# A change to a kernel

A Trainium2 kernel in raw Bass for eight cores. Each change is traced through the code before it is run; then its result is given, and at the end why.

## The inputs

From the reference program:

~~~python
kernel_name = 'mk_seq_postln_d1_jaxref_1024_fc5a3f'
def setup_inputs(seed: int = 0):
    np.random.seed(seed)
    _w = jnp.asarray
    def _L0_attn_setup():
        import jax, jax.numpy as jnp
        import numpy as np
        NUM_HEADS = 16
        key = jax.random.key(seed)
        ks = jax.random.split(key, 9)
        B, L, D = (8, 1024, 1024)
        H, dk, dv = (NUM_HEADS, 64, 64)
        s = 0.02
        return {'x': jax.random.normal(ks[0], (B, L, D), dtype=jnp.float32), 'Wq': jax.random.normal(ks[1], (D, H * dk), dtype=jnp.float32) * s, 'bq': jax.random.normal(ks[2], (H * dk,), dtype=jnp.float32) * s, 'Wk': jax.random.normal(ks[3], (D, H * dk), dtype=jnp.float32) * s, 'bk': jax.random.normal(ks[4], (H * dk,), dtype=jnp.float32) * s, 'Wv': jax.random.normal(ks[5], (D, H * dv), dtype=jnp.float32) * s, 'bv': jax.random.normal(ks[6], (H * dv,), dtype=jnp.float32) * s, 'Wo': jax.random.normal(ks[7], (H * dv, D), dtype=jnp.float32) * s, 'bo': jax.random.normal(ks[8], (D,), dtype=jnp.float32) * s}
    _L0_attn_in = _L0_attn_setup()
    def _L0_ffn_setup():
        import jax, jax.numpy as jnp
        import numpy as np
        EPS = 1e-05
        def _quantize(W):
            gamma = jnp.mean(jnp.abs(W))
            return jnp.clip(jnp.round(W / (gamma + EPS)), -1.0, 1.0)
        key = jax.random.key(seed)
        k_x, k_w1, k_b1, k_w2, k_b2 = jax.random.split(key, 5)
        n_embd = 1024
        d_ff = 4 * n_embd
        B, S = (4, 4096)
        bound1 = 1.0 / np.sqrt(n_embd)
        bound2 = 1.0 / np.sqrt(d_ff)
        x = jax.random.normal(k_x, (B, S, n_embd), dtype=jnp.float32)
        W1 = jax.random.uniform(k_w1, (d_ff, n_embd), jnp.float32, -bound1, bound1)
        b1 = jax.random.uniform(k_b1, (d_ff,), jnp.float32, -bound1, bound1)
        W2 = jax.random.uniform(k_w2, (n_embd, d_ff), jnp.float32, -bound2, bound2)
        b2 = jax.random.uniform(k_b2, (n_embd,), jnp.float32, -bound2, bound2)
        return {'x': x, 'W1': W1, 'b1': b1, 'W2': W2, 'b2': b2}
    _L0_ffn_in = _L0_ffn_setup()
    _d = {
        "L0_attn_x": _L0_attn_in["x"],
        "L0_attn_Wq": _L0_attn_in["Wq"],
        "L0_attn_bq": _L0_attn_in["bq"],
        "L0_attn_Wk": _L0_attn_in["Wk"],
        "L0_attn_bk": _L0_attn_in["bk"],
        "L0_attn_Wv": _L0_attn_in["Wv"],
        "L0_attn_bv": _L0_attn_in["bv"],
        "L0_attn_Wo": _L0_attn_in["Wo"],
        "L0_attn_bo": _L0_attn_in["bo"],
        "L0_ffn_W1": _L0_ffn_in["W1"],
        "L0_ffn_b1": _L0_ffn_in["b1"],
        "L0_ffn_W2": _L0_ffn_in["W2"],
        "L0_ffn_b2": _L0_ffn_in["b2"],
    }
    _x0 = _d["L0_attn_x"]
    _d["L0_attn_x"] = jax.random.normal(jax.random.fold_in(jax.random.key(seed), 1), (2, 8192, 1024), dtype=_x0.dtype)
    del _x0
    return _d
~~~

## The kernel

This version passes the check below. Parts that the changes do not touch are left out, as marked.

~~~python
import numpy as np
import concourse.bass as bass
import concourse.mybir as mybir
from concourse.bass_utils import run_bass_kernel_spmd
from contextlib import ExitStack
F32 = mybir.dt.float32
BF16 = mybir.dt.bfloat16
AF = mybir.ActivationFunctionType
ALU = mybir.AluOpType
AX = mybir.AxisListType
AP = bass.AP
NB = 4
NP = 16
STEPS = 32
QSTEPS = 64
PIECES = 2
BATCH = 4
HSTEPS = NP * STEPS
TOTAL = NB * HSTEPS
DRAIN = 3
PTR = 8
QR = 3
WR = 6
CR = 3
O_AT = 25
SOFT_SCALE = float(2.0 ** -10)
LN_EPS = 1e-5
QN = 4096 * 1024
RECS = 2
NORMS = RECS + 3
NORM_LAG = 3
LN_GAP = 13
def slots_of(group):
    return 64 if group[0] == "f2" else 16
def ffn_groups(h):
    return ([("o", h, t) for t in range(4)] + [("f1", h, i) for i in range(16)]
            + [("f2", h, i) for i in range(4)])
PRO = ([("k", 0, m) for m in range(4)] + [("q", 0, 0)] + [("v", 0, f) for f in range(4)])
HEADS = [[("q", 0, m) for m in range(1, 4)] + [("k", h, m) for h in range(1, 4) for m in range(4)]
         + [("v", h, f) for h in range(1, 4) for f in range(4)]
         + [("q", h, m) for h in range(1, 4) for m in range(4)]] + [ffn_groups(h) for h in range(3)]
ATT = [g for head in HEADS for g in head]
TAIL = ffn_groups(3)
GROUPS = PRO + ATT + TAIL
GIDX = {g: i for i, g in enumerate(GROUPS)}
NPRO, NATT = len(PRO), len(PRO) + len(ATT)
def value_step(p, g):
    if g < 6:
        r = (4, 4, 6, 6, 7, 7)[g]
    elif g == STEPS - 1:
        r = g + 2
    else:
        r = g + 3 if (g + 2) % BATCH == 1 else g + 2
    return STEPS * p + r
def sum_step(p, b):
    return STEPS * p + BATCH * b + BATCH + 1
assert all(value_step(0, g) < g + PTR for g in range(STEPS))
assert all(sum_step(0, g // BATCH) < g + PTR for g in range(STEPS))
VALUES = {}
for unit in range(NB * NP * STEPS):
    VALUES.setdefault(value_step(unit // STEPS, unit % STEPS), []).append((unit // STEPS, unit % STEPS))
SUMS = {sum_step(p, b): (p, b) for p in range(NB * NP) for b in range(STEPS // BATCH)}
def value_count(p, g):
    return STEPS * p + g + 1
def is_switch(group, k):
    return k % 8 == 4 if group[0] == "f2" else k == 8
def plan():
    at = {}
# ... lines 69 to 96 left out
FILL_AT = plan()
FILL = [0] * (TOTAL + DRAIN)
# ... lines 99 to 101 left out
ENDS = {FILL_AT[G][-1]: G for G in range(NPRO, NATT)}
def bank(G):
    if G < NPRO:
        return G % 3, G - 3
    if G < NATT:
        return 0, (G - 1 if G > NPRO else 6)
    i = G - NATT
    return i % 3, (G - 3 if i >= 3 else G - 1 if i == 0 else -1)
def side_plan():
    ends = set(ENDS)
    norm, prep = {}, {}
    def is_free(s, long):
        return not (s in norm or s in ends or s - 1 in ends or s + 1 in ends
                    or s % STEPS in (1, 2) or long and s % STEPS == 0)
    for p in range(NB * NP - 1):
        s = STEPS * (p + 1) + 4
        for k in range(NORMS):
            while not is_free(s, False):
                s += 1
            norm[s] = (p, k)
            s += 1
    s = 6
    for i in range(128):
        if i in (32, 64):
            s += 14
        while not is_free(s, i >= 64) or i >= 64 and s + 1 in norm:
            s += 1
        prep[s] = i
        s += 4 if i < 64 else 3
    return norm, prep
NORM, PREP = side_plan()
NORMED = {p: s for s, (p, k) in NORM.items() if k == NORMS - 1}
assert all(NORMED[NP * h - 1] < HSTEPS * h + O_AT for h in range(1, NB))
THR_AT = {s: i // 32 for s, i in PREP.items() if i in (31, 63)}
PREP_AT = {i: s for s, i in PREP.items()}
def chunk_group(c):
    h, i = c // 48, c % 48
    if i < 16:
        return GIDX["f1", h, i], True
    return GIDX["f2", h, (i - 16) // 8], (i - 16) % 8 == 7
def chunk_inc(c):
    return sum(1 for k in range(c + 1) if not chunk_group(k)[1])
CHUNK_INC = [chunk_inc(c) for c in range(48 * NB)]
STAGED = [g for g in PRO + ATT if g[0] == "q" or (g[0] in "kv" and g[1] >= 1)]
SIDX = {g: i for i, g in enumerate(STAGED)}
def staged_count(n, ring):
    return sum(32 if STAGED[k][0] == "q" else 16 for k in range(n + 1) if k % ring == n % ring)
SR = 3
KV_AT = 11
def build_nc():
    nc = bass.Bass("TRN2", target_bir_lowering=False)
    def dram(name, shape, dtype=F32, kind="ExternalInput"):
        return nc.dram_tensor(name, shape, dtype, kind=kind)
    xh = dram("x", [2048, 1024])
    xth = dram("xT", [NB, 128, 4096])
    wh = {k: dram(n, [128, 8192]) for k, n in (("q", "Wq"), ("k", "Wk"), ("v", "Wv"), ("o", "Wo"))}
# ... lines 158 to 160 left out
    yh = dram("y", [2048, 1024], kind="ExternalOutput")
    wq1h = dram("wq1", [16, 128, 2048], BF16, "Internal")
    wq2h = dram("wq2", [16, 128, 2048], BF16, "Internal")
    qsh = dram("qs", [NB, 64, 8192], BF16, "Internal")
    ksh = dram("ks", [NB, 128, 4096], BF16, "Internal")
    vsh = dram("vs", [NB, 128, 4096], BF16, "Internal")
    gscrh = dram("gscr", [256], F32, "Internal")
    off = [16512]
    def alloc(name, shape, dtype):
        at = off[0]
        nbytes = shape[-1] * (2 if dtype == BF16 else 4)
        off[0] = at + ((nbytes + 31) // 32) * 32
        assert off[0] <= 229344, f"sbuf overflow at {name}: {off[0]}"
        return nc.alloc_sbuf_tensor_at(name, shape, dtype, offset=at)
    K = alloc("K", [128, 4096], BF16)
    V = alloc("V", [128, 4096], BF16)
    ones = alloc("ones", [128, 32], BF16)
    Q = alloc("Q", [128, QR * 1024], BF16)
    PT = alloc("PT", [128, PTR * 1024], BF16)
# ... lines 180 to 184 left out
    x1 = alloc("x1", [128, 4096], F32)
    bo_bc = alloc("bo_bc", [128, 1024], F32)
    b2_bc = alloc("b2_bc", [128, 1024], F32)
    stg = alloc("stg", [128, SR * 1024], BF16)
    Wch = alloc("Wch", [128, CR * 1024], F32)
    tq = alloc("tq", [128, 1024], BF16)
    qout = alloc("qout", [128, 2048], BF16)
    b1c = alloc("b1c", [128, 32], F32)
    bvc = alloc("bvc", [128, 8], F32)
    gcol = alloc("gcol", [128, 64], F32)
    gacc = alloc("gacc", [128, 2], F32)
    grow = alloc("grow", [128, 128], F32)
    gsum = alloc("gsum", [128, 2], F32)
    thr = alloc("thr", [128, 4], F32)
    stats = alloc("stats", [128, 12], F32)
    mv = alloc("mv", [128, 8], F32)
    rstd = alloc("rstd", [128, 4], F32)
    vareps = alloc("vareps", [128, 1], F32)
    mhalf = alloc("mhalf", [128, 1], F32)
    warm = alloc("warm", [1, 16], F32)
    A0 = off[0]
    W = {"k": alloc("Wk_sb", [128, 8192], BF16), "v": alloc("Wv_sb", [128, 8192], BF16)}
    C0 = off[0]
    W["q"] = alloc("Wq_sb", [128, 8192], BF16)
    xT = [alloc(f"xT{i}", [128, 4096], BF16) for i in range(3)]
# ... lines 210 to 212 left out
    Wo = alloc("Wo_sb", [128, 8192], BF16)
# ... lines 214 to 219 left out
    with ExitStack() as es:
        E = es.enter_context
        psS = E(nc.psum_tensor("psS", [128, 2048], F32))
        psO = E(nc.psum_tensor("psO", [128, 1024], F32))
        psF = E(nc.psum_tensor("psF", [128, 1024], F32))
        def sem(name):
            return E(nc.semaphore(name))
        sW = {k: sem(f"sW{k}") for k in "kqvo"}
        sXT = [sem(f"sXT{i}") for i in range(3)]
        sBias, sBias2 = sem("sBias"), sem("sBias2")
        sStg = [sem(f"sStg{i}") for i in range(SR)]
        sQ = [sem(f"sQ{i}") for i in range(QR)]
        sK = [sem(f"sK{i}") for i in range(4)]
        sV = [sem(f"sV{i}") for i in range(4)]
        sRing = [sem(f"sRing{i}") for i in range(WR)]
        sWch = [sem(f"sWch{i}") for i in range(CR)]
        sQw = [sem(f"sQw{i}") for i in range(2)]
        sGs, sGr = sem("sGs"), sem("sGr")
        sX1 = [sem(f"sX1{i}") for i in range(4)]
        sY = [sem(f"sY{i}") for i in range(4)]
        sX1T = [sem(f"sX1T{i}") for i in range(2)]
        pS, pV, pF, pW, pX = sem("pS"), sem("pV"), sem("pF"), sem("pW"), sem("pX")
        pU = sem("pU")
        aExp = sem("aExp")
        vInit, vEv, vO, vRec, vMul = sem("vInit"), sem("vEv"), sem("vO"), sem("vRec"), sem("vMul")
        vHalf, vSwap, vSum = sem("vHalf"), sem("vSwap"), sem("vSum")
        vPrep, vGacc, vX1bf, vLn1, vY = sem("vPrep"), sem("vGacc"), sem("vX1bf"), sem("vLn1"), sem("vY")
# ... lines 247 to 249 left out
        def out_banks(G):
            i = bank(G)[0]
            if i == 0:
                return psF[:, 0:512], psF[:, 512:1024]
            at = (i - 1) * 1024
            return psS[:, at:at + 512], psS[:, at + 512:at + 1024]
        @blk.gpsimd
        def _(e):
            def load_xt(h):
                e.dma_start(xT[h % 3][:, :], AP(xth, h * 524288, [[4096, 128], [1, 4096]])
                            ).then_inc(sXT[h % 3], 16)
            def load_w(k):
                e.dma_start(W[k][:, :], wh[k].ap()[:, :]).then_inc(sW[k], 16)
            e.memset(mhalf[:, :], -0.5).then_inc(gInit, 1)
            load_xt(0)
# ... lines 265 to 269 left out
            def load_x1(h, t):
                if h > 0:
                    e.wait_ge(sY[t], 16 * h)
                e.dma_start(x1[:, t * 1024:t * 1024 + 1024],
                            AP(xh, (h * 512 + t * 128) * 1024, [[1024, 128], [1, 1024]])).then_inc(sX1[t], 16)
            def add_bo(h, t):
                e.wait_ge(sX1[t], 16 * (h + 1))
                e.tensor_tensor(x1[:, t * 1024:t * 1024 + 1024], x1[:, t * 1024:t * 1024 + 1024],
                                bo_bc[:, :], ALU.add).then_inc(gBo, 1)
            def add_b2(h, t):
                e.wait_ge(vLn1, 4 * h + t + 1)
                e.tensor_tensor(x1[:, t * 1024:t * 1024 + 1024], x1[:, t * 1024:t * 1024 + 1024],
                                b2_bc[:, :], ALU.add).then_inc(gB2, 1)
            def inverse_std(t):
                inverse[0] += 1
                e.wait_ge(vMv, inverse[0])
                if inverse[0] > 1:
                    e.wait_ge(gRstd, inverse[0] - 1)
                e.tensor_scalar(vareps[:, :], mv[:, 2 * t + 1:2 * t + 2], LN_EPS, None, ALU.add).then_inc(gVar, 1)
                e.wait_ge(gVar, inverse[0])
                e.tensor_tensor(rstd[:, t:t + 1], vareps[:, :], mhalf[:, :], ALU.pow).then_inc(gRstd, 1)
# ... lines 291 to 293 left out
            for s in range(TOTAL):
# ... lines 295 to 297 left out
                    inverse_std(GROUPS[ENDS[s]][2] - 1)
                    inverse_std(GROUPS[ENDS[s]][2])
                if s in ENDS:
                    kind, h, i = GROUPS[ENDS[s]]
                    if (kind, h, i) == ("q", 0, 3):
                        e.wait_ge(pF, ENDS[s] + 1)
                        load_xt(3)
                    if (kind, h, i) == ("k", 3, 3):
                        e.wait_ge(pF, ENDS[s] + 1)
                        e.dma_start(Wo[:, :], wh["o"].ap()[:, :]).then_inc(sW["o"], 16)
                        for t in range(4):
                            load_x1(0, t)
                        for t in range(4):
                            add_bo(0, t)
                    if kind == "o":
                        add_b2(h, i)
# ... lines 314 to 324 left out
        def _(e):
            e.dma_start(bk_bc[:, :], AP(bkh, 0, [[0, 128], [1, 1024]])).then_inc(sBias, 16)
            e.dma_start(bq_bc[:, :], AP(bqh, 0, [[0, 128], [1, 1024]])).then_inc(sBias, 16)
            e.dma_start(bvc[:, :], bvh.ap()[:, :]).then_inc(sBias, 16)
            e.dma_start(b1c[:, :], b1h.ap()[:, :]).then_inc(sBias, 16)
            def store_stage(G):
                kind, h, m = GROUPS[G]
                e.wait_ge(vEv, 2 * G + 2)
                n = SIDX[kind, h, m]
                at = (n % SR) * 1024
# ... lines 335 to 345 left out
            def load_q(p):
                h, j = p // 8, p % 8
                n = SIDX["q", h, j // 2]
                e.wait_ge(sStg[n % SR], staged_count(n, SR))
                if p >= QR:
                    e.wait_ge(pS, QSTEPS * (p - QR + 1))
                for par in range(2):
                    e.dma_start(Q[64 * par:64 * par + 64, (p % QR) * 1024:(p % QR) * 1024 + 1024],
                                AP(qsh, h * 524288 + j * 1024, [[8192, 64], [1, 1024]])).then_inc(sQ[p % QR], 16)
            def load_kv(h, m):
                p = NP * h - 1
# ... lines 357 to 362 left out
                e.dma_start(K[:, m * 1024:m * 1024 + 1024],
                            AP(ksh, h * 524288 + m * 1024, [[4096, 128], [1, 1024]])).then_inc(sK[m], 16)
                e.wait_ge(pV, value_count(p, 8 * m + 7))
                e.dma_start(AP(V, m * 128, [[4096, 128], [512, 8], [1, 128]]),
                            AP(vsh, h * 524288 + m * 128, [[4096, 128], [512, 8], [1, 128]])).then_inc(sV[m], 16)
            def load_chunk(c):
                if c >= WR:
                    G, ends = chunk_group(c - WR)
                    if ends:
                        e.wait_ge(pF, G + 1)
                    else:
                        e.wait_ge(pW, CHUNK_INC[c - WR])
                else:
                    e.wait_ge(pF, GIDX["q", 3, 3] + 1)
                i = c % 48
                if i < 16:
                    e.dma_start(ring[c % WR][:, :], AP(wq1h, i * 262144, [[2048, 128], [1, 2048]])
                                ).then_inc(sRing[c % WR], 16)
                else:
                    e.dma_start(ring[c % WR][:, :], AP(wq2h, (i % 16) * 262144, [[2048, 128], [1, 2048]])
                                ).then_inc(sRing[c % WR], 16)
            def prep_load(i):
                if i >= CR:
                    e.wait_ge(vPrep, i - CR + 1)
                src = w1h if i % 64 < 32 else w2h
                e.dma_start(Wch[:, (i % CR) * 1024:(i % CR) * 1024 + 1024],
                            AP(src, (i % 32 // 2) * 262144 + (i % 2) * 1024, [[2048, 128], [1, 1024]])
                            ).then_inc(sWch[i % CR], 16)
            def prep_store(i):
                e.wait_ge(vPrep, i + 1)
                dst = wq1h if i % 64 < 32 else wq2h
                e.dma_start(AP(dst, (i % 32 // 2) * 262144 + (i % 2) * 1024, [[2048, 128], [1, 1024]]),
                            qout[:, (i % 2) * 1024:(i % 2) * 1024 + 1024]).then_inc(sQw[i % 2], 16)
            def threshold(w):
                e.wait_ge(vGacc, w + 1)
                e.dma_start(AP(gscrh, 128 * w, [[1, 128], [1, 1]]), gacc[:, w:w + 1]).then_inc(sGs, 16)
                e.wait_ge(sGs, 16 * (w + 1))
                e.dma_start(grow[:, :], AP(gscrh, 128 * w, [[0, 128], [1, 128]])).then_inc(sGr, 16)
            def transpose_x1(h, t):
                e.wait_ge(vX1bf, 4 * h + t + 1)
                e.dma_start_transpose(AP(x1T, t * 128, [[4096, 128], [512, 8], [1, 128]]),
                                      x1bf[t % 2][:, :]).then_inc(sX1T[t % 2], 16)
            def store_y(h, t):
                e.wait_ge(vY, 4 * h + t + 1)
                e.dma_start(AP(yh, (h * 512 + t * 128) * 1024, [[1024, 128], [1, 1024]]),
                            x1[:, t * 1024:t * 1024 + 1024]).then_inc(sY[t], 16)
# ... lines 409 to 411 left out
            e.wait_ge(pS, 1)
            e.dma_start(bo_bc[:, :], AP(boh, 0, [[0, 128], [1, 1024]])).then_inc(sBias2, 16)
            e.dma_start(b2_bc[:, :], AP(b2h, 0, [[0, 128], [1, 1024]])).then_inc(sBias2, 16)
            for i in range(CR):
                prep_load(i)
            chunk = 0
            for s in range(TOTAL):
                if s in ENDS:
                    G = ENDS[s]
# ... lines 421 to 428 left out
                if s in PREP:
                    i = PREP[s]
                    if i + CR < 128:
                        prep_load(i + CR)
                    if i >= 64:
                        prep_store(i)
                if s in THR_AT:
                    threshold(THR_AT[s])
                if s % QSTEPS == 20 and 2 <= s // QSTEPS + 1 < NB * 8:
                    load_q(s // QSTEPS + 1)
                if (s - KV_AT) % 8 == 0 and KV_AT <= (s + STEPS) % HSTEPS < KV_AT + STEPS:
                    h = (s + STEPS) // HSTEPS
                    if 1 <= h < NB:
                        load_kv(h, ((s + STEPS) % HSTEPS - KV_AT) // 8)
                while chunk < 48 * NB:
# ... lines 444 to 448 left out
                        last = FILL_AT[G][15 if i < 16 else (i - 16) % 8 * 8 + 7]
                    else:
                        last = ENDS_OF["q", 3, 3]
                    if max(last, PREP_AT[65 + 2 * min(chunk, 31)]) > s:
                        break
                    if chunk < 48:
                        e.wait_ge(sQw[0], 16 * min(chunk + 1, 32))
                        e.wait_ge(sQw[1], 16 * min(chunk + 1, 32))
                    load_chunk(chunk)
                    chunk += 1
            for t in range(4):
                transpose_x1(NB - 1, t)
            while chunk < 48 * NB:
                load_chunk(chunk)
# ... lines 463 to 468 left out
        def _(e):
            def group_wait(G, second):
                prev = bank(G)[1]
                if prev >= 0:
                    e.wait_ge(vEv, 2 * prev + 1 + second)
            def proj_operands(G, tile, kc, lo, hi):
                kind, h, i = GROUPS[G]
                w, x = W[kind], xT[h % 3]
                if kind == "v":
                    at = kc * 1024 + (2 * i + tile) * 128
                    return w[lo:hi, at:at + 128], x[lo:hi, kc * 512:kc * 512 + 512]
                at = kc * 1024 + tile * 512
                return x[lo:hi, kc * 512 + i * 128:kc * 512 + i * 128 + 128], w[lo:hi, at:at + 512]
            def out_operands(G, tile, m, lo, hi):
                t, at = GROUPS[G][2], m * 1024 + tile * 512
                return A2[lo:hi, m * 512 + t * 128:m * 512 + t * 128 + 128], Wo[lo:hi, at:at + 512]
            def ffn1_operands(G, tile, kc, lo, hi):
                _, h, i = GROUPS[G]
                at = tile * 1024 + kc * 128
                return ring[(48 * h + i) % WR][lo:hi, at:at + 128], x1T[lo:hi, kc * 512:kc * 512 + 512]
            def ffn2_operands(G, tile, oc, lo, hi):
                _, h, i = GROUPS[G]
                c = 48 * h + 16 + 8 * i + oc // 4
                at = oc * 512 + (i // 2 * 2 + tile) * 128
                return hT[lo:hi, at:at + 128], ring[c % WR][lo:hi, (oc % 4) * 512:(oc % 4) * 512 + 512]
            OPERANDS = {"k": proj_operands, "q": proj_operands, "v": proj_operands, "o": out_operands,
                        "f1": ffn1_operands, "f2": ffn2_operands}
            def group_inputs(G):
                kind, h, i = GROUPS[G]
                if kind in "kqv" and (i == 0 or G == NPRO):
                    e.wait_ge(sXT[h % 3], 16 * (h // 3 + 1))
                    e.wait_ge(sW[kind], 16)
                if kind == "o":
                    if i == 0:
                        e.wait_ge(sW["o"], 16)
                    e.wait_ge(vMul, NP * h + 4 * i + 4)
                if kind == "f1":
                    if i == 0:
                        e.wait_ge(sX1T[0], 32 * (h + 1))
                        e.wait_ge(sX1T[1], 32 * (h + 1))
                    c = 48 * h + i
                    e.wait_ge(sRing[c % WR], 16 * (c // WR + 1))
                if kind == "f2" and i == 0:
                    e.wait_ge(vEv, 2 * G)
            def chunk_input(G, oc):
                _, h, i = GROUPS[G]
                c = 48 * h + 16 + 8 * i + oc // 4
                e.wait_ge(sRing[c % WR], 16 * (c // WR + 1))
            switches = [0]
            def filler_slots(G):
                kind = GROUPS[G][0]
                n = slots_of(GROUPS[G])
                X, Y = out_banks(G)
                def pair(kc, outs):
                    w = 128 // PIECES
                    for c in range(PIECES):
                        for upper in range(2):
                            tile, out = outs[upper]
                            lo = 64 * upper
                            st, mv_ = OPERANDS[kind](G, tile, kc, lo, lo + 64)
                            last = e.matmul(out[w * c:w * c + w, :], st[:, w * c:w * c + w], mv_,
                                            start=(k == 0), stop=(k == n - 1), tile_position=(lo, w * c))
                    return last
                group_inputs(G)
                for k in range(n):
                    if kind == "f2":
                        c, u = k // 8, k % 8
                        kc, side = 4 * c + u % 4, (u // 4 + c) % 2
                        if u == 0:
                            chunk_input(G, kc)
                    else:
                        kc, side = k % 8, k // 8
                    if is_switch(GROUPS[G], k):
                        e.wait_ge(pX, switches[0])
                    if k == 0:
                        group_wait(G, 1)
                    last = pair(kc, ((0, X), (1, Y)) if side == 0 else ((1, Y), (0, X)))
                    if k == n - 1:
                        last.then_inc(pF, 1)
                    elif is_switch(GROUPS[G], k + 1):
                        switches[0] += 1
                        last.then_inc(pX, 1)
                    elif kind == "f2" and k % 8 == 7:
                        last.then_inc(pW, 1)
                    yield
            def whole_group(G):
                kind = GROUPS[G][0]
                n = slots_of(GROUPS[G]) // 2
                X, Y = out_banks(G)
                group_inputs(G)
                for kc in range(n):
                    if kind == "f2" and kc % 4 == 0:
                        chunk_input(G, kc)
                    for tile, out in enumerate((X, Y)):
                        if kc == 0:
                            group_wait(G, tile)
                        st, mv_ = OPERANDS[kind](G, tile, kc, 0, 128)
                        mm = e.matmul(out, st, mv_, start=(kc == 0), stop=(kc == n - 1))
                    if kc == n - 1:
                        mm.then_inc(pF, 1)
                    elif kind == "f2" and kc % 4 == 3:
                        mm.then_inc(pW, 1)
            def filler():
                for G in range(NPRO, NATT):
                    yield from filler_slots(G)
            def scores(s):
                p, g = s // STEPS, s % STEPS
                h, pq = p // NP, s // QSTEPS
                if s % QSTEPS == 0:
                    e.wait_ge(sQ[pq % QR], 32 * (pq // QR + 1))
                if p % NP == 0 and h >= 1 and g % 8 == 0:
                    e.wait_ge(sK[g // 8], 16 * h)
                if s == 0:
                    e.wait_ge(vEv, 2 * NPRO)
                if s >= 2:
                    e.wait_ge(aExp, s - 1)
                at, q = (s % 2) * 1024, (pq % QR) * 1024 + (p % 2) * 512
                w = 128 // PIECES
                for c in range(PIECES):
                    for u in range(2):
                        k = g * 128 + w * c
                        last = e.matmul(psS[w * c:w * c + w, at + 512 * u:at + 512 * u + 512],
                                        K[64 * u:64 * u + 64, k:k + w], Q[64 * u:64 * u + 64, q:q + 512],
                                        start=True, stop=True, tile_position=(64 * u, w * c))
                last.then_inc(pS, 1)
            def values(p, g):
                h, m, fb = p // NP, g // 8, g % 8
                if g == 0 and p == 0:
                    e.wait_ge(vInit, 2)
                if g == 0 and p >= 1:
                    e.wait_ge(vO, p)
                if p % NP == 0 and h >= 1 and fb == 0:
                    e.wait_ge(sV[m], 16 * h)
                if p == NB * NP - 1 and g >= 30:
                    e.wait_ge(aExp, STEPS * p + g + 1)
                def weights(u, odd, half):
                    at = ((STEPS * p + g) % PTR) * 1024 + odd * 512 + half * 256
                    return PT[64 * u:64 * u + 64, at:at + 256]
                for odd in range(2):
                    v = fb * 512 + (2 * m + odd) * 64
                    for half in range(2):
                        for u in range(2):
                            last = e.matmul(psO[64 * half:64 * half + 64, 512 * u:512 * u + 256],
                                            V[64 * u:64 * u + 64, v:v + 64], weights(u, odd, half),
                                            start=(g == 0 and odd == 0), stop=(g == STEPS - 1 and odd == 1),
                                            tile_position=(64 * u, 64 * half), skip_group_check=True)
                last.then_inc(pV, 1)
            def sums(p, b):
                if p == NB * NP - 1 and b == STEPS // BATCH - 1:
                    e.wait_ge(aExp, STEPS * (p + 1))
                for g in range(BATCH * b, BATCH * b + BATCH):
                    for half in range(2):
                        for odd in range(2):
                            to = 64 * half + 32 * odd
                            at = ((STEPS * p + g) % PTR) * 1024 + odd * 512 + half * 256
                            last = e.matmul(psO[to:to + 32, 256:512], ones[:, :], PT[:, at:at + 256],
                                            start=False, stop=(g == STEPS - 1),
                                            tile_position=(0, to), skip_group_check=True)
                last.then_inc(pU, 1)
            for G in range(NPRO):
                whole_group(G)
# ... lines 630 to 644 left out
        def _(e):
            e.wait_ge(vInit, 1)
            e.activation(warm[0:1, 8:16], warm[0:1, 0:8], AF.Exp)
            for s in range(TOTAL):
                e.activation(PT[:, (s % PTR) * 1024:(s % PTR) * 1024 + 1024],
                             psS[:, (s % 2) * 1024:(s % 2) * 1024 + 1024], AF.Exp, scale=SOFT_SCALE
                             ).then_inc(aExp, 1).wait_op(pS, s + 1, "sem-ge")
        @blk.vector
        def _(e):
            own = [0]
            def done(ins):
                own[0] += 1
                ins.then_inc(vOwn, 1)
                e.wait_ge(vOwn, own[0])
            e.memset(warm[0:1, 0:8], 0.0).then_inc(vInit, 1)
            e.memset(ones[:, :], 1.0).then_inc(vInit, 1)
            def evacuate(G):
                kind, h, i = GROUPS[G]
                X, Y = out_banks(G)
                e.wait_ge(pF, G + 1)
                for tile, ps in enumerate((X, Y)):
                    if kind in "kqv":
                        n, at = SIDX.get((kind, h, i)), i * 1024 + tile * 512
                        if n is None:
                            dst = K[:, at:at + 512] if kind == "k" else V[:, at:at + 512]
                        else:
                            if n >= SR and tile == 0:
                                e.wait_ge(sStg[n % SR], staged_count(n - SR, SR))
                            dst = stg[:, (n % SR) * 1024 + tile * 512:(n % SR) * 1024 + tile * 512 + 512]
                        if kind == "v":
                            ins = e.tensor_scalar(dst, ps, bvc[:, 2 * i + tile:2 * i + tile + 1], None, ALU.add)
                        else:
                            bias = bk_bc if kind == "k" else bq_bc
                            ins = e.tensor_tensor(dst, ps, bias[:, tile * 512:tile * 512 + 512], ALU.add)
                    elif kind == "o":
                        if tile == 0:
                            e.wait_ge(gBo, 4 * h + i + 1)
                        at = i * 1024 + tile * 512
                        ins = e.tensor_tensor(x1[:, at:at + 512], ps, x1[:, at:at + 512], ALU.add)
                    elif kind == "f1":
                        oc = 2 * i + tile
                        ins = e.tensor_scalar(hT[:, oc * 512:oc * 512 + 512], ps, b1c[:, oc:oc + 1], 0.0,
                                              ALU.add, ALU.max)
                    else:
                        t = i // 2 * 2 + tile
                        if i % 2 == 0:
                            e.wait_ge(gB2, 4 * h + t + 1)
                        at = t * 1024 + (i % 2) * 512
                        ins = e.tensor_tensor(x1[:, at:at + 512], ps, x1[:, at:at + 512], ALU.add)
                    ins.then_inc(vEv, 1)
                if kind == "o":
                    moments(G, i)
                if kind == "f2" and i % 2 == 1:
                    moments(G, i - 1)
                    moments(G, i)
            def moments(G, t):
                e.wait_ge(vEv, 2 * G + 2)
                e.bn_stats(stats[:, 0:6], x1[:, t * 1024:t * 1024 + 512])
                done(e.bn_stats(stats[:, 6:12], x1[:, t * 1024 + 512:t * 1024 + 1024]))
                e.bn_aggr(mv[:, 2 * t:2 * t + 2], stats[:, :]).then_inc(vMv, 1)
                moved[0] += 1
                e.wait_ge(vMv, moved[0])
            moved, normed = [0], [0]
            def norm1(h, t):
                normed[0] += 1
                e.wait_ge(gRstd, normed[0])
                k = 2 * h + t // 2
                if k >= 1:
                    e.wait_ge(sX1T[t % 2], 16 * k)
                x = x1[:, t * 1024:t * 1024 + 1024]
                e.tensor_scalar(x1bf[t % 2][:, :], x, mv[:, 2 * t:2 * t + 1], rstd[:, t:t + 1],
                                ALU.subtract, ALU.mult).then_inc(vX1bf, 1)
                e.wait_ge(vX1bf, 4 * h + t + 1)
                e.tensor_scalar(x, x, mv[:, 2 * t:2 * t + 1], rstd[:, t:t + 1],
                                ALU.subtract, ALU.mult).then_inc(vLn1, 1)
            def norm2(h, t):
                normed[0] += 1
                e.wait_ge(gRstd, normed[0])
                x = x1[:, t * 1024:t * 1024 + 1024]
                e.tensor_scalar(x, x, mv[:, 2 * t:2 * t + 1], rstd[:, t:t + 1],
                                ALU.subtract, ALU.mult).then_inc(vY, 1)
            def normalize(G):
                kind, h, i = GROUPS[G]
                if kind == "o":
                    norm1(h, i)
                elif kind == "f2" and i % 2 == 1:
                    norm2(h, i - 1)
                    norm2(h, i)
            def prepare(i):
                c = (i % CR) * 1024
                q = (i % 2) * 1024
                e.wait_ge(sWch[i % CR], 16 * (i // CR + 1))
                if i < 64:
                    e.reduce_sum(gcol[:, i:i + 1], Wch[:, c:c + 1024], AX.X, apply_absolute_value=True
                                 ).then_inc(vPrep, 1)
                    if i % 32 == 31:
                        w = i // 32
                        e.wait_ge(vPrep, i + 1)
                        e.reduce_sum(gacc[:, w:w + 1], gcol[:, 32 * w:32 * w + 32], AX.X).then_inc(vGacc, 1)
                    return
                w = i % 64 // 32
                e.wait_ge(vPrep, i)
                if i >= 66:
                    e.wait_ge(sQw[i % 2], 16 * ((i - 64) // 2))
                done(e.tensor_scalar(tq[:, :], Wch[:, c:c + 1024], thr[:, 2 * w + 1:2 * w + 2], None, ALU.is_lt))
                e.scalar_tensor_tensor(qout[:, q:q + 1024], Wch[:, c:c + 1024], thr[:, 2 * w:2 * w + 1], tq[:, :],
                                       ALU.is_gt, ALU.subtract).then_inc(vPrep, 1)
            def threshold(w):
                e.wait_ge(sGr, 16 * (w + 1))
                done(e.reduce_sum(gsum[:, w:w + 1], grow[:, :], AX.X))
                c1, c2 = 0.5 / QN, 0.5 * LN_EPS
                e.tensor_scalar(thr[:, 2 * w:2 * w + 1], gsum[:, w:w + 1], c1, c2, ALU.mult, ALU.add)
                done(e.tensor_scalar(thr[:, 2 * w + 1:2 * w + 2], gsum[:, w:w + 1], -c1, -c2, ALU.mult, ALU.add))
            def take_sums(p):
                e.wait_ge(pV, value_count(p, STEPS - 1))
                if p >= 1:
                    e.wait_ge(vMul, p)
                e.wait_ge(pU, STEPS // BATCH * (p + 1))
                e.tensor_copy(o_sb[:, :], psO[:, 0:512]).then_inc(vHalf, 1)
                e.wait_ge(vHalf, p + 1)
                e.tensor_tensor(o_sb[:, 0:256], psO[:, 512:768], o_sb[:, 0:256], ALU.add).then_inc(vO, 1)
            def swap_quarters(p):
                e.wait_ge(vO, p + 1)
                for q in range(4):
                    a, b = 32 * q, 32 * (q ^ 1)
                    e.tensor_copy(t_sb[a:a + 32, :], o_sb[b:b + 32, 256:512]).then_inc(vSwap, 1)
            def add_quarters(p):
                e.wait_ge(vSwap, 4 * (p + 1))
                e.tensor_tensor(u_sb[:, :], o_sb[:, 256:512], t_sb[:, :], ALU.add).then_inc(vSum, 1)
            def invert(p, k):
                e.wait_ge(vSum, p + 1)
                c = k * (256 // RECS)
                e.reciprocal(rec[:, c:c + 256 // RECS], u_sb[:, c:c + 256 // RECS]).then_inc(vRec, 1)
            def divide(p):
                e.wait_ge(vRec, RECS * (p + 1))
                e.tensor_tensor(AP(A2, (p % NP) * 32, [[4096, 128], [512, 8], [1, 32]]),
                                o_sb[:, 0:256], rec[:, :], ALU.mult).then_inc(vMul, 1)
            def normalize_queries(p, k):
                if k == 0:
                    swap_quarters(p)
                elif k == 1:
                    add_quarters(p)
                elif k < RECS + 2:
                    invert(p, k - 2)
                else:
                    divide(p)
            e.wait_ge(sBias, 4 * 16)
            for G in range(NPRO):
                evacuate(G)
            thr_due = {}
            for s in range(TOTAL):
                p, r = s // STEPS - 1, s % STEPS
                if s in ENDS:
                    evacuate(ENDS[s])
                if s - NORM_LAG in ENDS:
                    normalize(ENDS[s - NORM_LAG])
                if r == 2 and p >= 0:
                    take_sums(p)
                if s in NORM:
                    normalize_queries(*NORM[s])
                if s in PREP:
                    prepare(PREP[s])
                    if s in THR_AT:
                        thr_due[s + 11] = THR_AT[s]
                if s in thr_due:
                    threshold(thr_due[s])
            p = NB * NP - 1
            take_sums(p)
            for k in range(NORMS):
                normalize_queries(p, k)
            for G in range(NATT, len(GROUPS)):
                evacuate(G)
                normalize(G)
    return nc
ENDS_OF = {GROUPS[G]: s for s, G in ENDS.items()}
# ... lines 820 to 822 left out
    def f32(a):
        return np.ascontiguousarray(np.asarray(a, dtype=np.float32))
    def rows(w):
        return f32(f32(w).reshape(8, 128, 1024).transpose(1, 0, 2).reshape(128, 8192))
    x = f32(L0_attn_x).reshape(16384, 1024)
    def parted(w):
        return f32(w).reshape(-1, 2, 32, 8, 2).transpose(0, 1, 4, 3, 2).reshape(-1, 1024)
# ... lines 830 to 846 left out
~~~

## The check

Each version is built for the chip and then run in the instruction-level simulator with its race detector on. The run must end, and the outputs must be finite and agree with the reference within bounds. A version can fail by a data race, a semaphore race, a deadlock, NaN or inf, wrong values, a read of memory that it has not written, or a refusal by the build. The simulator fills memory that was never written with NaN and refuses most reads of bytes that still belong to an earlier tile.

## Change 1, to the kernel above

~~~diff
--- before.py
+++ after.py
@@ -21,7 +21,8 @@
 PTR = 8
 QR = 3
 WR = 6
-CR = 3
+CR = 4
+QO = 8
 O_AT = 25
 SOFT_SCALE = float(2.0 ** -10)
 LN_EPS = 1e-5
@@ -31,13 +32,14 @@
 NORM_LAG = 3
 LN_GAP = 13
 def slots_of(group):
-    return 64 if group[0] == "f2" else 16
+    return 64 if group[0] == "f2" else 1 if group[0] == "t" else 16
 def ffn_groups(h):
     return ([("o", h, t) for t in range(4)] + [("f1", h, i) for i in range(16)]
             + [("f2", h, i) for i in range(4)])
 PRO = ([("k", 0, m) for m in range(4)] + [("q", 0, 0)] + [("v", 0, f) for f in range(4)])
 HEADS = [[("q", 0, m) for m in range(1, 4)] + [("k", h, m) for h in range(1, 4) for m in range(4)]
-         + [("v", h, f) for h in range(1, 4) for f in range(4)]
+         + [("t", 0, 0)] + [("v", 1, f) for f in range(4)] + [("v", 2, f) for f in range(4)] + [("t", 0, 1)]
+         + [("v", 3, f) for f in range(4)]
          + [("q", h, m) for h in range(1, 4) for m in range(4)]] + [ffn_groups(h) for h in range(3)]
 ATT = [g for head in HEADS for g in head]
 TAIL = ffn_groups(3)
@@ -109,6 +111,7 @@
     return i % 3, (G - 3 if i >= 3 else G - 1 if i == 0 else -1)
 def side_plan():
     ends = set(ENDS)
+    ends_of = {GROUPS[G]: s for s, G in ENDS.items()}
     norm, prep = {}, {}
     def is_free(s, long):
         return not (s in norm or s in ends or s - 1 in ends or s + 1 in ends
@@ -122,18 +125,20 @@
             s += 1
     s = 6
     for i in range(128):
-        if i in (32, 64):
-            s += 14
+        if i == 64:
+            s = max(s, ends_of["t", 0, 0] + 2)
         while not is_free(s, i >= 64) or i >= 64 and s + 1 in norm:
             s += 1
         prep[s] = i
-        s += 4 if i < 64 else 3
+        s += 3
     return norm, prep
 NORM, PREP = side_plan()
 NORMED = {p: s for s, (p, k) in NORM.items() if k == NORMS - 1}
 assert all(NORMED[NP * h - 1] < HSTEPS * h + O_AT for h in range(1, NB))
-THR_AT = {s: i // 32 for s, i in PREP.items() if i in (31, 63)}
 PREP_AT = {i: s for s, i in PREP.items()}
+for w, (summed, used) in enumerate(((31, 64), (63, 96))):
+    at = next(s for s, G in ENDS.items() if GROUPS[G] == ("t", 0, w))
+    assert PREP_AT[summed] + 4 <= at < PREP_AT[used]
 def chunk_group(c):
     h, i = c // 48, c % 48
     if i < 16:
@@ -164,7 +169,6 @@
     qsh = dram("qs", [NB, 64, 8192], BF16, "Internal")
     ksh = dram("ks", [NB, 128, 4096], BF16, "Internal")
     vsh = dram("vs", [NB, 128, 4096], BF16, "Internal")
-    gscrh = dram("gscr", [256], F32, "Internal")
     off = [16512]
     def alloc(name, shape, dtype):
         at = off[0]
@@ -188,13 +192,12 @@
     stg = alloc("stg", [128, SR * 1024], BF16)
     Wch = alloc("Wch", [128, CR * 1024], F32)
     tq = alloc("tq", [128, 1024], BF16)
-    qout = alloc("qout", [128, 2048], BF16)
+    qout = alloc("qout", [128, QO * 1024], BF16)
     b1c = alloc("b1c", [128, 32], F32)
     bvc = alloc("bvc", [128, 8], F32)
     gcol = alloc("gcol", [128, 64], F32)
     gacc = alloc("gacc", [128, 2], F32)
-    grow = alloc("grow", [128, 128], F32)
-    gsum = alloc("gsum", [128, 2], F32)
+    ones32 = alloc("ones32", [128, 128], F32)
     thr = alloc("thr", [128, 4], F32)
     stats = alloc("stats", [128, 12], F32)
     mv = alloc("mv", [128, 8], F32)
@@ -233,8 +236,7 @@
         sV = [sem(f"sV{i}") for i in range(4)]
         sRing = [sem(f"sRing{i}") for i in range(WR)]
         sWch = [sem(f"sWch{i}") for i in range(CR)]
-        sQw = [sem(f"sQw{i}") for i in range(2)]
-        sGs, sGr = sem("sGs"), sem("sGr")
+        sQw = [sem(f"sQw{i}") for i in range(QO)]
         sX1 = [sem(f"sX1{i}") for i in range(4)]
         sY = [sem(f"sY{i}") for i in range(4)]
         sX1T = [sem(f"sX1T{i}") for i in range(2)]
@@ -301,10 +303,14 @@
                     kind, h, i = GROUPS[ENDS[s]]
                     if (kind, h, i) == ("q", 0, 3):
                         e.wait_ge(pF, ENDS[s] + 1)
-                        load_xt(3)
+                        for c in range(8):
+                            e.dma_start(xT[0][:, 512 * c:512 * c + 512],
+                                        AP(xth, 3 * 524288 + 512 * c, [[4096, 128], [1, 512]])).then_inc(sXT[0], 16)
                     if (kind, h, i) == ("k", 3, 3):
                         e.wait_ge(pF, ENDS[s] + 1)
-                        e.dma_start(Wo[:, :], wh["o"].ap()[:, :]).then_inc(sW["o"], 16)
+                        for c in range(16):
+                            e.dma_start(Wo[:, 512 * c:512 * c + 512], wh["o"].ap()[:, 512 * c:512 * c + 512]
+                                        ).then_inc(sW["o"], 16)
                         for t in range(4):
                             load_x1(0, t)
                         for t in range(4):
@@ -392,12 +398,7 @@
                 e.wait_ge(vPrep, i + 1)
                 dst = wq1h if i % 64 < 32 else wq2h
                 e.dma_start(AP(dst, (i % 32 // 2) * 262144 + (i % 2) * 1024, [[2048, 128], [1, 1024]]),
-                            qout[:, (i % 2) * 1024:(i % 2) * 1024 + 1024]).then_inc(sQw[i % 2], 16)
-            def threshold(w):
-                e.wait_ge(vGacc, w + 1)
-                e.dma_start(AP(gscrh, 128 * w, [[1, 128], [1, 1]]), gacc[:, w:w + 1]).then_inc(sGs, 16)
-                e.wait_ge(sGs, 16 * (w + 1))
-                e.dma_start(grow[:, :], AP(gscrh, 128 * w, [[0, 128], [1, 128]])).then_inc(sGr, 16)
+                            qout[:, (i % QO) * 1024:(i % QO) * 1024 + 1024]).then_inc(sQw[i % QO], 16)
             def transpose_x1(h, t):
                 e.wait_ge(vX1bf, 4 * h + t + 1)
                 e.dma_start_transpose(AP(x1T, t * 128, [[4096, 128], [512, 8], [1, 128]]),
@@ -432,8 +433,6 @@
                         prep_load(i + CR)
                     if i >= 64:
                         prep_store(i)
-                if s in THR_AT:
-                    threshold(THR_AT[s])
                 if s % QSTEPS == 20 and 2 <= s // QSTEPS + 1 < NB * 8:
                     load_q(s // QSTEPS + 1)
                 if (s - KV_AT) % 8 == 0 and KV_AT <= (s + STEPS) % HSTEPS < KV_AT + STEPS:
@@ -452,8 +451,8 @@
                     if max(last, PREP_AT[65 + 2 * min(chunk, 31)]) > s:
                         break
                     if chunk < 48:
-                        e.wait_ge(sQw[0], 16 * min(chunk + 1, 32))
-                        e.wait_ge(sQw[1], 16 * min(chunk + 1, 32))
+                        for i in (2 * min(chunk, 31), 2 * min(chunk, 31) + 1):
+                            e.wait_ge(sQw[i % QO], 16 * (i // QO + 1))
                     load_chunk(chunk)
                     chunk += 1
             for t in range(4):
@@ -496,11 +495,11 @@
             def group_inputs(G):
                 kind, h, i = GROUPS[G]
                 if kind in "kqv" and (i == 0 or G == NPRO):
-                    e.wait_ge(sXT[h % 3], 16 * (h // 3 + 1))
+                    e.wait_ge(sXT[h % 3], 144 if h == 3 else 16)
                     e.wait_ge(sW[kind], 16)
                 if kind == "o":
                     if i == 0:
-                        e.wait_ge(sW["o"], 16)
+                        e.wait_ge(sW["o"], 256)
                     e.wait_ge(vMul, NP * h + 4 * i + 4)
                 if kind == "f1":
                     if i == 0:
@@ -519,6 +518,14 @@
                 kind = GROUPS[G][0]
                 n = slots_of(GROUPS[G])
                 X, Y = out_banks(G)
+                if kind == "t":
+                    w = GROUPS[G][2]
+                    e.wait_ge(vInit, 3)
+                    e.wait_ge(vGacc, w + 1)
+                    group_wait(G, 1)
+                    e.matmul(X[:, 0:1], ones32[:, :], gacc[:, w:w + 1], start=True, stop=True).then_inc(pF, 1)
+                    yield
+                    return
                 def pair(kc, outs):
                     w = 128 // PIECES
                     for c in range(PIECES):
@@ -528,6 +535,10 @@
                             st, mv_ = OPERANDS[kind](G, tile, kc, lo, lo + 64)
                             last = e.matmul(out[w * c:w * c + w, :], st[:, w * c:w * c + w], mv_,
                                             start=(k == 0), stop=(k == n - 1), tile_position=(lo, w * c))
+                            if k == 0 and c == 0 and bank(G)[1] >= 0:
+                                last.wait_op(vEv, 2 * bank(G)[1] + 1 + tile, "sem-ge")
+                            if c == 0 and is_switch(GROUPS[G], k):
+                                last.wait_op(pX, switches[0], "sem-ge")
                     return last
                 group_inputs(G)
                 for k in range(n):
@@ -538,10 +549,6 @@
                             chunk_input(G, kc)
                     else:
                         kc, side = k % 8, k // 8
-                    if is_switch(GROUPS[G], k):
-                        e.wait_ge(pX, switches[0])
-                    if k == 0:
-                        group_wait(G, 1)
                     last = pair(kc, ((0, X), (1, Y)) if side == 0 else ((1, Y), (0, X)))
                     if k == n - 1:
                         last.then_inc(pF, 1)
@@ -580,8 +587,6 @@
                     e.wait_ge(sK[g // 8], 16 * h)
                 if s == 0:
                     e.wait_ge(vEv, 2 * NPRO)
-                if s >= 2:
-                    e.wait_ge(aExp, s - 1)
                 at, q = (s % 2) * 1024, (pq % QR) * 1024 + (p % 2) * 512
                 w = 128 // PIECES
                 for c in range(PIECES):
@@ -590,6 +595,8 @@
                         last = e.matmul(psS[w * c:w * c + w, at + 512 * u:at + 512 * u + 512],
                                         K[64 * u:64 * u + 64, k:k + w], Q[64 * u:64 * u + 64, q:q + 512],
                                         start=True, stop=True, tile_position=(64 * u, w * c))
+                        if s >= 2 and c == 0:
+                            last.wait_op(aExp, s - 1, "sem-ge")
                 last.then_inc(pS, 1)
             def values(p, g):
                 h, m, fb = p // NP, g // 8, g % 8
@@ -658,10 +665,18 @@
                 e.wait_ge(vOwn, own[0])
             e.memset(warm[0:1, 0:8], 0.0).then_inc(vInit, 1)
             e.memset(ones[:, :], 1.0).then_inc(vInit, 1)
+            e.memset(ones32[:, :], 1.0).then_inc(vInit, 1)
             def evacuate(G):
                 kind, h, i = GROUPS[G]
                 X, Y = out_banks(G)
                 e.wait_ge(pF, G + 1)
+                if kind == "t":
+                    c1, c2 = 0.5 / QN, 0.5 * LN_EPS
+                    e.tensor_scalar(thr[:, 2 * i:2 * i + 1], X[:, 0:1], c1, c2, ALU.mult, ALU.add)
+                    e.tensor_scalar(thr[:, 2 * i + 1:2 * i + 2], X[:, 0:1], -c1, -c2, ALU.mult, ALU.add
+                                    ).then_inc(vEv, 2)
+                    e.wait_ge(vEv, 2 * G + 2)
+                    return
                 for tile, ps in enumerate((X, Y)):
                     if kind in "kqv":
                         n, at = SIDX.get((kind, h, i)), i * 1024 + tile * 512
@@ -732,7 +747,7 @@
                     norm2(h, i)
             def prepare(i):
                 c = (i % CR) * 1024
-                q = (i % 2) * 1024
+                q = (i % QO) * 1024
                 e.wait_ge(sWch[i % CR], 16 * (i // CR + 1))
                 if i < 64:
                     e.reduce_sum(gcol[:, i:i + 1], Wch[:, c:c + 1024], AX.X, apply_absolute_value=True
@@ -744,17 +759,11 @@
                     return
                 w = i % 64 // 32
                 e.wait_ge(vPrep, i)
-                if i >= 66:
-                    e.wait_ge(sQw[i % 2], 16 * ((i - 64) // 2))
+                if i >= 64 + QO:
+                    e.wait_ge(sQw[i % QO], 16 * ((i - 64) // QO))
                 done(e.tensor_scalar(tq[:, :], Wch[:, c:c + 1024], thr[:, 2 * w + 1:2 * w + 2], None, ALU.is_lt))
                 e.scalar_tensor_tensor(qout[:, q:q + 1024], Wch[:, c:c + 1024], thr[:, 2 * w:2 * w + 1], tq[:, :],
                                        ALU.is_gt, ALU.subtract).then_inc(vPrep, 1)
-            def threshold(w):
-                e.wait_ge(sGr, 16 * (w + 1))
-                done(e.reduce_sum(gsum[:, w:w + 1], grow[:, :], AX.X))
-                c1, c2 = 0.5 / QN, 0.5 * LN_EPS
-                e.tensor_scalar(thr[:, 2 * w:2 * w + 1], gsum[:, w:w + 1], c1, c2, ALU.mult, ALU.add)
-                done(e.tensor_scalar(thr[:, 2 * w + 1:2 * w + 2], gsum[:, w:w + 1], -c1, -c2, ALU.mult, ALU.add))
             def take_sums(p):
                 e.wait_ge(pV, value_count(p, STEPS - 1))
                 if p >= 1:
@@ -791,7 +800,6 @@
             e.wait_ge(sBias, 4 * 16)
             for G in range(NPRO):
                 evacuate(G)
-            thr_due = {}
             for s in range(TOTAL):
                 p, r = s // STEPS - 1, s % STEPS
                 if s in ENDS:
@@ -804,10 +812,6 @@
                     normalize_queries(*NORM[s])
                 if s in PREP:
                     prepare(PREP[s])
-                    if s in THR_AT:
-                        thr_due[s + 11] = THR_AT[s]
-                if s in thr_due:
-                    threshold(thr_due[s])
             p = NB * NP - 1
             take_sums(p)
             for k in range(NORMS):
~~~

### Trace

1. The diff, in order.
   - `CR` goes 3→4, and `QO = 8` is new.
   - Two one-slot "t" groups enter `HEADS[0]`.
   - `side_plan` drops the 14-step gaps, spaces preps by 3 and starts prep 64 after t0. Asserts replace `THR_AT`.
   - `gscr`, `grow`, `gsum`, `sGs`, `sGr` and both `threshold` functions go; `ones32` arrives. `qout` has 8 slots and `sQw` has 8 semaphores.
   - The `xT[0]` reload becomes 8 DMAs and `Wo` becomes 16, with waits of 144 and 256.
   - Chunk loads wait for two particular `sQw` slots.
   - PE gets an fp32 matmul for "t". The waits on `vEv`, `pX` and `aExp` move onto matmuls.
   - `evacuate` gets a "t" branch that writes `thr`.

2. Space. `Wch` grows by 4096 bytes per partition and `qout` by 12288. `ones32` replaces `grow` at 512, and `gsum` frees 32. Growth is 16352 bytes, against `off[0] <= 229344`. Allocation lines are left out, so no total can be formed; the assert decides, and nothing printed shows it exceeded.

3. Group numbering. `GIDX`, `NATT` and `ENDS` all derive from `GROUPS`. `STAGED` takes only "q" and later "k"/"v", so "t" gets no staging slot and the staged order is unchanged. `bank(G)` gives "t" psF with previous group G-1. `plan` is partly left out. `ENDS` is keyed by step, so could a one-slot group share its end step with its neighbour? The successor needs the predecessor's evacuation, since all ATT groups use one bank pair, which suggests a gap, but the printed lines do not show it. The new `next(...)` would fail if a "t" entry were overwritten; a neighbour's entry is not tested. This stays a residual risk.

4. The t matmul's inputs. `ones32` is written by the third `vInit` increment, and PE has `e.wait_ge(vInit, 3)`. `gacc[:, w:w+1]` is written with `.then_inc(vGacc, 1)`, and PE waits for w+1. The product is a sum over 128 partitions, delivered to all 128, as the old broadcast row and reduction gave. Operands are SBUF fp32 [128,128] and [128,1], with fp32 PSUM output of one column: legal for TensorE. The later write of `gacc[:, 1:2]` is disjoint from column 0.

5. The t matmul's bank. Could it meet row tiles of the preceding group still writing psF? `group_wait(G, 1)` demands `vEv >= 2*prev+2`, so both halves were evacuated after `pF`. The next group waits for 2G+1 and 2G+2, supplied together by `.then_inc(vEv, 2)` on the second read of X; the first read is ahead of it on a FIFO engine. No overlap results.

6. Increment by 2. The Trainium skill's overview lists compute semaphores as incrementing by 1. Is 2 refused? No printed line restricts it, and DMA increments show amounts other than 1 exist, but the doubt remains. Numerically vEv stays at 2(G+1) after each group, so all later thresholds hold.

7. thr's readers. `evacuate` waits `vEv >= 2G+2` before returning, which covers the same-engine read-after-write that the VectorE page warns about. Prep 64 has `s >= ends_of["t",0,0] + 2`; prep 96 is held after t1 by the assert `at < PREP_AT[used]`. With `PREP_AT[summed] + 4 <= at`, the DVE issues the gacc reduction before the evacuation that would wait on it, so no cycle forms. Should spacing fail, the assert would refuse the build; with about 240 slots before t0 and preps every three or so free steps, prep 31 comes near step 130 at most, well earlier.

8. Wch ring of 4. Loads 0–3 precede the loop. At prep i, load i+4 waits `vPrep >= i+1`, which is the reader of the same slot. Prep 64 reads slot 0 at count 16*17, and the last, prep 127, slot 3 at 16*32. One load per slot is in flight.

9. qout ring. Preps 64–71 use slots 0–7 fresh. Prep 72 waits `sQw[0] >= 16`, store 64. Prep 127 waits `sQw[7] >= 112`, the seven stores 71, 79, …, 119. Store 72 cannot start before store 64 finished, so no two stores fill one semaphore together.

10. Chunk reads. Chunk 0 waits units 0 and 1 (preps 64, 65): slots 0 and 1 at 16. Chunk 15 waits units 30, 31: slots 6, 7 at 64. Chunk 16 reads wq2 block 0 from preps 96, 97, units 32, 33: slots 0, 1 at 80. Chunk 31 waits units 62, 63 at 128. Chunks 32–47 wait only on those last two, but they reread wq2 blocks for which chunks 16–31 had waited on the same issuing queue. Each wait is after the corresponding store is issued, by `PREP_AT[65 + 2 * min(chunk, 31)] > s`. Every reread block therefore has its completion behind it.

11. Split loads. sXT[0] reaches 16 + 8*16 = 144; sW["o"] reaches 16*16 = 256. Each wait is for the full total, so interleaved engine completions cannot satisfy it early. The pieces tile 4096 and 8192 columns. The `pF` waits before overwriting remain. Head 0's waits of 16 precede the `pF` that releases the reload.

12. Filler waits on matmuls. At k=0, side 0, c=0: u=0 writes X after 2*prev+1, u=1 writes Y after 2*prev+2. DVE may then read Y while PE writes X, but those are different banks. c=1 follows in matmul program order. `is_switch` is never true at k=0, so each matmul carries one wait; the matmuls with increments have c=1. At k=8 both c=0 matmuls wait `pX`, raised by the final matmul of k=7, so the row-tile swap in each bank is still separated.

13. scores. Both c=0 matmuls wait `aExp >= s-1` before either bank of the psS half is rewritten. Do `values` and `sums`, which read `PT` later, lose that wait? `PT` is their moving operand; the TensorE page says MATMULs stay in program order and only LDWEIGHTS is pulled ahead. The stationaries V and `ones` keep their own `wait_ge`. The main PE loop is left out, but at step s units up to s-2 are covered when scores come first, and the drain waits are printed. PT ordering is thus retained.

14. Other users of "t". `normalize` ignores the kind, and Pool tests named kinds. The SP lines at `ENDS` are left out; a test on "kqv" or `SIDX` would skip it, unseen.

15. Weighing. No traced path yields a race, hang or wrong number. The riskiest new access is the thr read in prep 64, closed by `e.wait_ge(vEv, 2 * G + 2)` together with the prep spacing. Residual risks, in order, are a build refusal (space, asserts, increment of 2), then a hidden scheduling collision. A pass is forecast.

Verdict before the run: it passes the check (chance of passing: 77 in 100).

### Result

The version passed the check. It also gave the right result on a Trainium2 chip.

## Why change 1 passed

A near version failed with a data race:

~~~text
PsumBankConflict: PSUM bank conflict (core 0): PE WRITE(psF) and the earlier DVE READ(psF) both use PSUM bank 6, partitions 0-31, and nothing orders them: the earlier instruction is DVE instruction #151 and engine PE is only synchronized with DVE instructions through #150.
Prior Instruction I-47283 : DVE TensorScalarPtr out=[dt.float32@thr_65_set+1:[[4, 128], [1, 1]]] in=[dt.float32@psF_set:[[1024, 128], [1, 1]], -0.00000011920928955078125, -0.000005] op0=AluOpType.mult reverse0=False op1=AluOpType.add reverse1=False apply_transpose=False is_tensor_scalar_addr=False is_scalar_tensor_tensor=False is_tensor_tensor_scan=False negate_second_output=False  update:S[vEv]++1
[cut]
~~~

From that version to this one:

~~~diff
--- before.py
+++ after.py
@@ -673,7 +673,7 @@
                 if kind == "t":
                     c1, c2 = 0.5 / QN, 0.5 * LN_EPS
-                    e.tensor_scalar(thr[:, 2 * i:2 * i + 1], X[:, 0:1], c1, c2, ALU.mult, ALU.add).then_inc(vEv, 1)
+                    e.tensor_scalar(thr[:, 2 * i:2 * i + 1], X[:, 0:1], c1, c2, ALU.mult, ALU.add)
                     e.tensor_scalar(thr[:, 2 * i + 1:2 * i + 2], X[:, 0:1], -c1, -c2, ALU.mult, ALU.add
-                                    ).then_inc(vEv, 1)
+                                    ).then_inc(vEv, 2)
                     e.wait_ge(vEv, 2 * G + 2)
                     return
~~~

The place most easily broken is psF's first bank after a "t" group. The "t" branch of `evacuate` reads `X[:, 0:1]` twice, while the moved wait lets the next group's first X matmul start at a threshold only one count above `2 * prev`: `last.wait_op(vEv, 2 * bank(G)[1] + 1 + tile, "sem-ge")` with `tile` 0.

In the near version the first `tensor_scalar` gave `vEv` one increment. That alone reached `2 * prev + 1`, so PE could write X while the second read was outstanding. The message fits: the earlier access is the DVE read writing `thr_65_set+1` with the negative constants, the second read for w=0, and PE is synchronized only through #150, likely the first read. The PE write is not identified beyond psF; likely it belongs to `("v", 1, 0)`.

Here `.then_inc(vEv, 2)` sits on the second read alone, so both thresholds are met only after both reads; VectorE is strict FIFO. The removed `group_wait(G, 1)` asked for `2 * prev + 2` before any k=0 matmul.

The deciding rule is the Trainium skill's PSUM page, matched by the message: two engines on one bank and quadrant must be ordered, a read against a write included.

The trace in hindsight. Step 5 decided it: it names both thresholds, the single increment of 2 and the first read ahead of it on a FIFO engine. The single increment on the second read is what the near version lacked. Recounted: 16352 bytes, 144, 256, 112, 80 and 128 all hold. Step 15 ranked the `thr` read riskiest, while the near version broke at the bank that step 5 had closed. The result settles the doubts in steps 2, 3 and 6: the build accepted the space and the increment of 2, and the run passed with these group ends. Steps 3, 13 and 14 rested partly on left-out lines (`plan`, the main PE loop, the SP lines at `ENDS`); step 7's "near step 130 at most" was an estimate.

To carry over. When a group that reads one PSUM bank twice joins a scheme that counts one evacuation per bank, check that the count releasing that bank's next matmul is reached only after the last read.
